# A change to a kernel

A Trainium2 kernel in raw Bass for eight cores. Each change is traced through the code before it is run; then its result is given, and at the end why.

## The inputs

From the reference program:

~~~python
kernel_name = 'mk_recurrent_d1_jaxref_1024_9f5075'
def setup_inputs(seed: int = 0):
    np.random.seed(seed)
    _w = jnp.asarray
    def _L0_attn_setup():
        import jax, jax.numpy as jnp
        import numpy as np
        DECAY_MIN = 0.9
        DECAY_MAX = 0.999
        def _reference_tuple_inner(x, Wq, Wk, Wv, Wo, bo, Wg, bg, decay_param):
            B, L, D = x.shape
            M = Wq.shape[1]
            decay = DECAY_MIN + jax.nn.sigmoid(decay_param) * (DECAY_MAX - DECAY_MIN)
            q = x @ Wq
            k = x @ Wk
            v = x @ Wv
            gates = jax.nn.sigmoid(x @ Wg + bg)[..., 0]
            S0 = jnp.zeros((B, M, M), x.dtype)
            def scan_fn(S, inp):
                q_t, k_t, v_t, g_t = inp
                gk = k_t * g_t[:, None]
                gv = v_t * g_t[:, None]
                S = decay * S + gk[:, :, None] * gv[:, None, :]
                out_t = jnp.einsum('bd,bde->be', q_t, S)
                return (S, out_t)
            S_final, outs = jax.lax.scan(scan_fn, S0, (q.transpose(1, 0, 2), k.transpose(1, 0, 2), v.transpose(1, 0, 2), gates.T))
            outs = outs.transpose(1, 0, 2)
            y = outs @ Wo + bo
            return (y, S_final)
        key = jax.random.key(seed)
        ks = jax.random.split(key, 6)
        B, L, D, M = (8, 4096, 1024, 64)
        s = 0.02
        return {'x': jax.random.normal(ks[0], (B, L, D), jnp.float32), 'Wq': jax.random.normal(ks[1], (D, M), jnp.float32) * s, 'Wk': jax.random.normal(ks[2], (D, M), jnp.float32) * s, 'Wv': jax.random.normal(ks[3], (D, M), jnp.float32) * s, 'Wo': jax.random.normal(ks[4], (M, D), jnp.float32) * s, 'bo': jnp.zeros((D,), jnp.float32), 'Wg': jax.random.normal(ks[5], (D, 1), jnp.float32) * s, 'bg': jnp.zeros((1,), jnp.float32), 'decay_param': jnp.full((1,), 0.5, jnp.float32)}
    _L0_attn_in = _L0_attn_setup()
    def _L0_ffn_setup():
        import jax, jax.numpy as jnp
        import numpy as np
        DIM = 1024
        HIDDEN = 3072
        SCALE = 1.0 / 127.0
        def _dequant(w_int, dtype):
            return w_int.astype(dtype) * jnp.asarray(SCALE, dtype)
        key = jax.random.key(seed)
        k_x, k_g, k_u, k_d = jax.random.split(key, 4)
        x = jax.random.normal(k_x, (4, 2048, DIM), dtype=jnp.float32)
        w_gate = jax.random.randint(k_g, (HIDDEN, DIM), -127, 128, dtype=jnp.int32)
        w_up = jax.random.randint(k_u, (HIDDEN, DIM), -127, 128, dtype=jnp.int32)
        w_down = jax.random.randint(k_d, (DIM, HIDDEN), -127, 128, dtype=jnp.int32)
        return {'x': x, 'w_gate': w_gate, 'w_up': w_up, 'w_down': w_down}
    _L0_ffn_in = _L0_ffn_setup()
    _d = {
        "L0_attn_x": _L0_attn_in["x"],
        "L0_attn_Wq": _L0_attn_in["Wq"],
        "L0_attn_Wk": _L0_attn_in["Wk"],
        "L0_attn_Wv": _L0_attn_in["Wv"],
        "L0_attn_Wo": _L0_attn_in["Wo"],
        "L0_attn_bo": _L0_attn_in["bo"],
        "L0_attn_Wg": _L0_attn_in["Wg"],
        "L0_attn_bg": _L0_attn_in["bg"],
        "L0_attn_decay_param": _L0_attn_in["decay_param"],
        "L0_ffn_w_gate": _L0_ffn_in["w_gate"],
        "L0_ffn_w_up": _L0_ffn_in["w_up"],
        "L0_ffn_w_down": _L0_ffn_in["w_down"],
    }
    _x0 = _d["L0_attn_x"]
    _d["L0_attn_x"] = jax.random.normal(jax.random.fold_in(jax.random.key(seed), 1), (4, 4096, 1024), dtype=_x0.dtype)
    del _x0
    return _d
~~~

## The kernel

This version passes the check below. Parts that the changes do not touch are left out, as marked.

~~~python
import numpy as np
import ml_dtypes
from contextlib import ExitStack
import concourse.bass as bass
import concourse.mybir as mybir
from concourse.bass_utils import run_bass_kernel_spmd
F32 = mybir.dt.float32
F16 = mybir.dt.float16
BF16 = mybir.dt.bfloat16
I32 = mybir.dt.int32
AF = mybir.ActivationFunctionType
OP = mybir.AluOpType
D = 1024
M = 64
H = 3072
N = 2048
NH = N // 2
NCH = N // 128
HCH = NCH // 2
NDC = D // 128
NHC = H // 128
WC = 194
NXS = 4
NGU = 5
NPAIR = NHC // 2
NCST = 64 + 192 + 4 + NCH + 2
QS = float(np.float32(1.0 / 127.0))
HS = 2.0 ** -7
EPS = 1e-5
DECAY_MIN, DECAY_MAX = 0.9, 0.999
SIDE = ("tr", "cw", "kvg", "qkT", "px", "S0", "score", "recur")
PLAIN = [(0, 0), (1, 0), (0, 1), (1, 1)]
DSEQ = [(0, 1), (0, 5), (0, 2), (0, 6), (1, 1), (0, 7), (0, 3), (0, 4), (1, 5), (1, 6), (1, 2), (1, 7), (1, 3), (1, 4)]
DSEQ += [(P, m) for P in range(2, 8) for m in (1, 5, 6, 2, 7, 3, 4)]
def down_stage(half, hooks, norms):
    out = []
    for k, (P, m) in enumerate(DSEQ[28 * half:28 * half + 28]):
        p = P % 4
        sums = lambda *which: [("SD", (P + 1, i)) for i in which] if p < 3 else []
        tail = lambda n: [("dres", (P, n)), ("dst", (P, n))]
        out.append(("dp", (P, m)))
        out += norms.get(k, [])
# ... lines 43 to 75 left out
def stage_order():
# ... lines 77 to 89 left out
    order += [("gate", 3), ("plain", 3), ("up", 3), ("h", 3), ("TS_1", 1), ("kvg", 5), ("kvg_ev", 5),
              ("wd_load", 0), ("wd_load", 1), ("decay_2", 0)]
    slots = [[] for _ in range(4 * NPAIR)]
    slots[4] = [("kvg", 6), ("kvg_ev", 6), ("cw", 0)]
    slots[5] = [("kvg", 7), ("kvg_ev", 7)]
    slots[8] = [("gates_0", 0)]
    slots[10] = [("gates_1", 0)]
    slots[12] = [("kvs_v", 0)]
    slots[16] = [("kvs_k", 0)]
    for i in range(16):
        slots[max(4, 3 + 2 * i)].append(("px_sq", i))
        slots[5 + 2 * i].append(("px", i))
        if i % 2 == 1 and i // 2 + 2 < 8:
            slots[5 + 2 * i].append(("px_load", i // 2 + 2))
    for c in range(HCH):
        slots[10 + 2 * c].append(("qkT", c))
    slots[36] += [("px_gates_0", 0)]
    slots[37] += [("px_gates_1", 0)]
    slots[40] += [("px_gates_2", 0)]
# ... lines 109 to 128 left out
    hooks = {0: [("recur", 4)], 1: [("score", 5), ("mask", 5)], 3: [("recur", 5)], 4: [("score", 6), ("mask", 6)],
             6: [("recur", 6), ("score", 7), ("mask", 7)], 8: [("recur", 7)]}
    hook = lambda k: hooks.setdefault(k, [])
    at = (7, 8, 9, 11, 12, 13, 15, 16)
    norms = {at[j] + 2: [("norm", 8 + j)] for j in range(1, 8)}
# ... lines 134 to 143 left out
    for i in range(4):
        hook(21 + i).append(("T_half", i))
    hook(26).extend([("S_half", 0), ("qkT", 8)])
    hook(27).extend([("S_half", 1), ("qkT", 9)])
    order += down_stage(0, hooks, norms)
    slots = [[] for _ in range(4 * NPAIR)]
    for c in range(2, HCH):
        slots[c].append(("qkT", 8 + c))
    slots[2].append(("gates_0", 1))
    slots[4].append(("gates_1", 1))
    slots[6].append(("kvs_v", 1))
    slots[7].append(("kvs_k", 1))
    for k in range(HCH):
        slots[12 + 3 * k] += [("score", 8 + k), ("mask", 8 + k)]
        slots[14 + 3 * k] += [("recur", 8 + k)]
# ... lines 159 to 168 left out
def build_nc():
    nc = bass.Bass("TRN2", target_bir_lowering=False)
    xpfm = nc.dram_tensor("xpfm", [8, 128, NDC * 256], F32, kind="ExternalInput").ap()
    xtm = nc.dram_tensor("xtm", [N, D], F32, kind="ExternalInput").ap()
    wall = nc.dram_tensor("wall", [128, NDC * WC], F32, kind="ExternalInput").ap()
    wob = nc.dram_tensor("wob", [M + 1, D], F32, kind="ExternalInput").ap()
    wgu = nc.dram_tensor("wgu", [NHC, 128, 2048], I32, kind="ExternalInput").ap()
    wdt = nc.dram_tensor("wdt", [NHC, 128, 1024], I32, kind="ExternalInput").ap()
    cst = nc.dram_tensor("cst", [128, NCST], F32, kind="ExternalInput").ap()
    out = nc.dram_tensor("out", [N, D], F32, kind="ExternalOutput").ap()
    order = stage_order()
    with ExitStack() as stack:
        E_ = stack.enter_context
        sb = lambda name, shape, dt: E_(nc.sbuf_tensor(name, shape, dt))
        xnT = sb("xnT", [128, NDC * NH], F16)
        wd = sb("wd", [128, NHC * 1024], F16)
        hT = sb("hT", [128, NHC * NH], F16)
        gu = [sb(f"gu{i}", [128, 2048], F16) for i in range(NGU)]
        xs = [sb(f"xs{i}", [128, D], F32) for i in range(NXS)]
        xnt_all = sb("xnt_all", [128, 2 * D], F16)
        xpsq_all = sb("xpsq_all", [128, 2 * D], BF16)
        S_w = [sb(f"S_w{i}", [128, 1024], F16) for i in range(4)]
        m5 = [sb(f"m5_{i}", [128, 512], F32) for i in range(2)]
        wa = sb("wa", [128, NDC * WC], BF16)
        wo = sb("wo", [M + 1, D], BF16)
        kv = sb("kv", [128, HCH * 128], BF16)
        kvs = sb("kvs", [128, HCH * 128], BF16)
        kvp = sb("kvp", [128, NCH * 128], BF16)
        qtk = sb("qtk", [128, HCH * 64], BF16)
        qkT = sb("qkT", [M, HCH * 256], BF16)
        outsa = sb("outsa", [M + 1, NH], BF16)
        pt = [sb(f"pt{i}", [128, 128], BF16) for i in range(2)]
        S_bf = [sb(f"S_bf{i}", [M, M], BF16) for i in range(2)]
        sg_all = sb("sg_all", [128, 3 * 512], F32)
        xr = [sb(f"xr{i}", [128, D], F32) for i in range(2)]
        con = sb("con", [128, NCST], F32)
        pw = sb("pw", [128, 4 + NCH], F32)
        cwn = sb("cwn", [128, 129], F32)
        bst = [sb(f"bst{i}", [128, 12], F32) for i in range(2)]
        mv = sb("mv", [128, 2 * NCH], F32)
        ve = sb("ve", [128, NCH], F32)
        rs = sb("rs", [128, NCH], F32)
# ... lines 211 to 214 left out
        t16 = [sb(f"t16_{i}", [128, NCH], F32) for i in range(6)]
        g8 = sb("g8", [128, NCH], F32)
        gw8 = sb("gw8", [128, NCH], F32)
        gd8 = sb("gd8", [128, NCH], F32)
        e8 = [sb(f"e8_{i}", [128, HCH], F32) for i in range(3)]
        econst = sb("econst", [128, 1], F32)
        mhalf = sb("mhalf", [128, 1], F32)
# ... lines 222 to 225 left out
        xpsq = [xpsq_all[:, D * i:D * i + D] for i in range(2)]
        SD_home = [xpsq_all[:].bitcast(F16), kvp[:].bitcast(F16)]
        T_w = [t[:].bitcast(F16) for t in xs]
        xp = [t[:].bitcast(BF16) for t in xr]
        sg = [sg_all[:, 512 * i:512 * i + 512] for i in range(3)]
        id16 = con[:, 0:64].bitcast(F16)
        idb, tril, mean_w = (con[:, 64 * i:64 * i + 64].bitcast(BF16) for i in range(1, 4))
        kbf = con[:, 64:256].bitcast(BF16)
        pexp = con[:, 256:260 + NCH]
        decb, bgb = con[:, 260 + NCH:261 + NCH], con[:, 261 + NCH:262 + NCH]
        bank = [E_(nc.psum_tensor(f"bank{i}", [128, 512], F32)) for i in range(8)]
        W_A, W_B, W_D = bank[4:6], bank[0:2], bank[2:4]
        sem = lambda name: E_(nc.semaphore(name))
# ... lines 239 to 292 left out
        dve_kvp = sem("dve_kvp")
        dve_S0 = sem("dve_S0")
        dve_mask = sem("dve_mask")
        dve_state = sem("dve_state")
# ... lines 297 to 304 left out
        dve_dadd = sem("dve_dadd")
        pool_dec = sem("pool_dec")
        pool_pw = sem("pool_pw")
        pool_rs = sem("pool_rs")
        pool_nb = sem("pool_nb")
        pool_e = sem("pool_e")
        pool_prs = sem("pool_prs")
        pool_pe = sem("pool_pe")
        pool_res = sem("pool_res")
        def x_tile(i):
            if 4 <= i < 8:
                return wd[:, (i + 4) * 2048:(i + 5) * 2048].bitcast(F32)
            return xs[i % NXS][:]
        def x_landed(i):
            return (ld_x[i], 16) if i < 8 else (ld_x[i % NXS], 16 * (i // NXS))
        def xnT_by_act(i):
            return i in (1, 6) or i >= 8
        def xnT_done(i):
            if xnT_by_act(i):
                return act_xnT, sum(xnT_by_act(j) for j in range(i + 1))
            return dve_xnT, sum(not xnT_by_act(j) for j in range(i + 1))
        def read_out(stage, i):
            if stage == "tr":
                return xnT_done(i)
            sem_of = {"cw": dve_cw, "kvg": dve_kvg, "qkT": act_qkT, "px": dve_px, "S0": dve_S0,
                      "score": dve_mask, "recur": dve_state}
            return sem_of[stage], i + 1
# ... lines 332 to 339 left out
        def gu_loads(idx):
            return 16 * (idx // NGU + 1)
        def hcols(hc, n0, n):
            return slice(hc * NH + n0, hc * NH + n0 + n)
        DGROUP = ((0, 0), (1, 1), (0, 1), (1, 0))
        def dprod(P, m):
            return DSEQ.index((P, m)) + 1
# ... lines 347 to 362 left out
        def TD_copy(i, d):
            return bass.AP(hT, 2 * d * NH + (i - 2) * 256, [[NHC * NH, 128], [NH, 2], [1, 256]])
        def TD_copied(P, i):
            return (i == 2 and P in (2, 3)) or (i in (3, 4) and P == 3)
        def wd_cols(hc, dh, n):
            if n == 1:
                return wd[:, hc * 1024 + dh * 512:hc * 1024 + dh * 512 + 512]
            return bass.AP(wd, hc * 1024 + dh * 512, [[NHC * 1024, 128], [1024, n], [1, 512]])
        def td_done(half, i):
            return ((6, 9, 12, 15), (6, 21, 24, 27))[half][i - 1]
        def sd_done(P, i):
            return 18 * (P // 4) + 4 * (P % 4) + 2 + i
        def SD_chunks(i, d, n):
            if i < 3:
                return SD_home[i - 1][:, d * 128:(d + n) * 128]
            return S_w[(2 if i == 3 else 0) + d // 8][:, d % 8 * 128:(d % 8 + n) * 128]
        def res_added(f):
            return (pool_res, f + 1) if f < 16 else (dve_res, f - 15)
        D_A, D_B, D_D = bank[4:6], bank[0], bank[2]
        D_WO = [bank[1], bank[3], bank[1], bank[3]]
        block = stack.enter_context(nc.Block())
        @block.tensor
        def _(pe):
            def gate(k):
                hc, nh = PLAIN[k]
                if nh == 0:
                    pe.wait_ge(ld_gate[hc % NGU], gu_loads(hc))
                if hc == 0:
                    pe.wait_ge(*xnT_done((1, 6)[nh]))
                    pe.wait_ge(*xnT_done(nh * 4 + 3))
                if k >= 3:
                    pe.wait_ge(act_silu, k - 2)
                    pe.wait_ge(dve_h, k - 2)
                for dc in range(NDC):
                    mm = pe.matmul(out=bank[2 * (k % 3)][:], lhsT=gu[hc % NGU][:, dc * 128:(dc + 1) * 128],
                                   rhs=xnT[:, dc * NH + nh * 512:dc * NH + nh * 512 + 512],
                                   start=(dc == 0), stop=(dc == NDC - 1))
                mm.then_inc(pe_gate, 1)
            def up(k):
                hc, nh = PLAIN[k]
                if nh == 0:
                    pe.wait_ge(ld_up[hc % NGU], gu_loads(hc))
                for dc in range(NDC):
                    mm = pe.matmul(out=bank[2 * (k % 3) + 1][:],
                                   lhsT=gu[hc % NGU][:, 1024 + dc * 128:1024 + (dc + 1) * 128],
                                   rhs=xnT[:, dc * NH + nh * 512:dc * NH + nh * 512 + 512],
                                   start=(dc == 0), stop=(dc == NDC - 1))
                mm.then_inc(pe_up, 1)
            def product(out, weight, moving, start):
                for d in range(4):
                    mm = pe.matmul(out=out[:], lhsT=weight(d), rhs=moving(d), start=(start and d == 0),
                                   stop=(d == 3), skip_group_check=True)
                return mm
            def win(k):
# ... lines 417 to 419 left out
                A = lambda m, r, c: lambda d: buf[r - 1][:, m * 1024 + (4 * c - 4 + d) * 128:
                                                         m * 1024 + (4 * c - 3 + d) * 128]
                B = lambda r, c: lambda d: xnT[:, (4 * r - 4 + d) * NH + (c - 1) * 512:
                                               (4 * r - 4 + d) * NH + c * 512]
                S = lambda i, m: lambda d: S_w[i - 1][:, m * 512 + d * 128:m * 512 + (d + 1) * 128]
                T = lambda i: lambda d: T_w[i - 1][:, d * 512:(d + 1) * 512]
                if q == 0:
# ... lines 427 to 429 left out
                    else:
                        pe.wait_ge(act_silu, 4 * g)
                    product(W_A[0], A(0, 1, 1), B(1, 1), True).then_inc(pe_m1, 1)
                    product(W_D[0], S(1, 0), T(1), True).then_inc(pe_m5, 1)
                    if g == NPAIR:
                        pe.wait_ge(act_final, 16)
                        pe.wait_ge(dve_sg, 16)
                    else:
                        pe.wait_ge(dve_h, 4 * g)
                    product(W_A[1], A(1, 1, 1), B(1, 1), True).then_inc(pe_m1, 1)
                    product(W_D[1], S(1, 1), T(1), True).then_inc(pe_m5, 1)
                elif q == 1:
                    pe.wait_ge(dve_S, 4 * w + 2)
                    pe.wait_ge(act_seed, 4 * w + 1)
                    product(W_A[0], S(2, 0), T(2), False).then_inc(pe_m6, 1)
                    product(W_B[0], A(0, 1, 2), B(2, 1), False).then_inc(pe_m2, 1)
                    pe.wait_ge(act_seed, 4 * w + 3)
                    product(W_A[1], S(2, 1), T(2), False).then_inc(pe_m6, 1)
                    product(W_B[1], A(1, 1, 2), B(2, 1), False).then_inc(pe_m2, 1)
                elif q == 2:
                    if first:
                        pe.wait_ge(dve_S, 4 * w + 4)
                    pe.wait_ge(dve_add, 4 * w + 1)
                    product(W_A[0], S(3, 0), T(3), False).then_inc(pe_m7, 1)
                    product(W_D[0], S(4, 0), B(2, 2), False).then_inc(pe_m3, 1)
                    pe.wait_ge(dve_add, 4 * w + 2)
                    product(W_A[1], S(3, 1), T(3), False).then_inc(pe_m7, 1)
                else:
                    if first:
                        pe.wait_ge(dve_T, 4 * half + 4)
                    pe.wait_ge(dve_add, 4 * w + 3)
                    product(W_A[0], A(0, 2, 2), T(4), False).then_inc(pe_m4, 1)
                    product(W_D[1], S(4, 1), B(2, 2), False).then_inc(pe_m3, 1)
                    pe.wait_ge(dve_add, 4 * w + 4)
                    product(W_A[1], A(1, 2, 2), T(4), False).then_inc(pe_m4, 1)
            def dproduct(out, h, w, start, d0=0, d1=12):
                for d in range(d0, d1):
                    mm = pe.matmul(out=out[:], lhsT=h(d), rhs=w(d), start=(start and d == 0),
                                   stop=(d == 11), skip_group_check=True)
                return mm
            def wo_product(P, n):
                r, dh = DGROUP[n]
                f, c = 4 * P + n, 2 * P + r
                if f == 0:
                    pe.wait_ge(ld_wo, 16)
                if f >= 2:
                    pe.wait_ge(dve_sg, f - 1)
                pe.wait_ge(dve_state, c + 1)
                pe.matmul(out=D_WO[n][:], lhsT=outsa[:, c % 8 * 128:(c % 8 + 1) * 128],
                          rhs=wo[:, dh * 512:(dh + 1) * 512], start=True, stop=True).then_inc(pe_wo, 1)
            def dp(P, m):
                half, p = P // 4, P % 4
                hblk = lambda r, c: lambda d: hT[:, hcols(12 * (c - 1) + d, (2 * p + r - 1) * 128, 128)]
                wblk = lambda r: lambda d: wd_cols(12 * (r - 1) + d, r - 1, 1)
                B21 = lambda d: wd_cols(12 + d, 0, 1)
                sums = lambda i: lambda d: SD_chunks(i, d, 1)
                tsum = lambda i: lambda d: TD_copy(i, d) if TD_copied(P, i) else TD_home(half, i, d, 1)
                A = D_A[p % 2]
                if m == 1:
# ... lines 489 to 492 left out
                    if P == 0:
                        pe.wait_ge(ld_wd[0], 16 * 12)
                        pe.wait_ge(ld_wd[1], 16 * 12)
                    mm = dproduct(A, hblk(1, 1), wblk(1), True)
                elif m == 5:
                    if p == 0:
# ... lines 499 to 502 left out
                    pe.wait_ge(dve_SD, sd_done(P, 1))
                    mm = dproduct(D_D, sums(1), tsum(1), True)
                elif m == 6:
                    pe.wait_ge(act_dseed, 2 * P + 1)
# ... lines 507 to 510 left out
                    pe.wait_ge(dve_SD, sd_done(P, 2))
                    mm = dproduct(A, sums(2), tsum(2), False)
                elif m == 2:
                    pe.wait_ge(act_dseed, 2 * P + 1)
                    mm = dproduct(D_B, hblk(1, 2), B21, False)
                elif m == 7:
                    pe.wait_ge(dve_dadd, 2 * P + 1)
# ... lines 518 to 521 left out
                    pe.wait_ge(dve_SD, sd_done(P, 3))
                    mm = dproduct(A, sums(3), tsum(3), False)
                elif m == 3:
                    pe.wait_ge(dve_SD, sd_done(P, 4))
                    mm = dproduct(D_D, sums(4), wblk(2), False)
                else:
                    pe.wait_ge(dve_dadd, 2 * P + 2)
                    if p == 0:
                        pe.wait_ge(dve_TD, td_done(half, 4))
                    elif P == 3:
                        pe.wait_ge(ld_tc[2], 16 * 3)
                    dproduct(A, hblk(2, 2), tsum(4), False, 0, 6)
                    wo_product(P, 3)
                    mm = dproduct(A, hblk(2, 2), tsum(4), False, 6, 12)
                mm.then_inc(pe_dprod, 1)
            pe.wait_ge(ld_const, 16)
            for stage, i in order:
                ps = side_bank.get((stage, i))
                if (stage, i) in side_free:
                    pe.wait_ge(*side_free[stage, i])
                if stage == "warm":
                    for n in range(i):
                        pe.matmul(out=bank[7][:, 0:384], lhsT=idb, rhs=kbf, start=True, stop=True)
                elif stage == "tr":
                    if 4 <= i < 8:
                        pe.wait_ge(*xnT_done(i - 2))
                    pe.wait_ge(act_norm, i + 1)
                    for dc in range(NDC):
                        mm = pe.transpose(out=ps.bitcast(F16)[:, dc * 128:(dc + 1) * 128],
                                          in_=xnt[i % 2][:, dc * 128:(dc + 1) * 128],
                                          identity=id16)
                    mm.then_inc(pe_tr, 1)
                elif stage == "cw":
                    for dc in range(NDC):
                        mm = pe.matmul(out=ps[:, 0:129], lhsT=mean_w,
                                       rhs=wa[:, dc * WC:dc * WC + 129],
                                       start=(dc == 0), stop=(dc == NDC - 1))
                    mm.then_inc(pe_cw, 1)
                elif stage == "kvg":
                    if i == 0:
                        pe.wait_ge(ld_wa, 16)
                    pe.wait_ge(*xnT_done(i))
                    for dc in range(NDC):
                        c0 = dc * NH + (i % 8) * 128
                        mm = pe.matmul(out=ps[:, 0:WC], lhsT=xnT[:, c0:c0 + 128],
                                       rhs=wa[:, dc * WC:(dc + 1) * WC],
                                       start=(dc == 0), stop=(dc == NDC - 1))
                    mm.then_inc(pe_kvg, 1)
                elif stage == "qkT":
                    c = i % 8
                    pe.wait_ge(dve_kvg, i + 1)
                    pe.transpose(out=ps.bitcast(BF16)[0:M, 0:128], in_=qtk[:, c * 64:(c + 1) * 64],
                                 identity=idb)
                    pe.transpose(out=ps.bitcast(BF16)[0:M, 128:256],
                                 in_=kv[:, c * 128:c * 128 + 64],
                                 identity=idb).then_inc(pe_qkT, 1)
                elif stage == "px":
                    t, c0 = i // 2, i % 2 * 1024
                    if i % 2 == 0:
                        pe.wait_ge(ld_xp[t % 2], 16 * (t // 2 + 1))
                    for dc in range(NDC):
                        pe.matmul(out=ps[:, 0:130], lhsT=xp[t % 2][:, c0 + dc * 128:c0 + (dc + 1) * 128],
                                  rhs=wa[:, dc * WC:dc * WC + 130],
                                  start=(dc == 0), stop=(dc == NDC - 1))
                    pe.wait_ge(act_pxsq, i + 1)
                    for dc in range(NDC):
                        mm = pe.matmul(out=ps[:, 130:131], lhsT=xpsq[i % 2][:, dc * 128:(dc + 1) * 128],
                                       rhs=wa[:, 129:130],
                                       start=(dc == 0), stop=(dc == NDC - 1))
                    mm.then_inc(pe_px, 1)
                elif stage == "S0":
                    pe.wait_ge(dve_kvp, 2)
                    for cc in range(NCH):
                        mm = pe.matmul(out=ps[0:M, 0:M], lhsT=kvp[:, cc * 128:cc * 128 + 64],
                                       rhs=kvp[:, cc * 128 + 64:(cc + 1) * 128],
                                       start=(cc == 0), stop=(cc == NCH - 1))
                    mm.then_inc(pe_S0, 1)
                elif stage == "score":
                    c = i % 8
                    pe.wait_ge(act_qkT, i + 1)
                    pe.matmul(out=ps[:, 0:128], lhsT=qkT[:, c * 256 + 128:(c + 1) * 256],
                              rhs=qkT[:, c * 256:c * 256 + 128],
                              start=True, stop=True).then_inc(pe_score, 1)
                elif stage == "recur":
                    c = i % 8
                    pe.wait_ge(dve_mask, i + 1)
                    if c == 0:
                        pe.wait_ge(dve_kvs, i // 8 + 1)
                    if i == 0:
                        pe.wait_ge(dve_S0, 1)
                    else:
                        pe.wait_ge(dve_state, i)
                    v_c = kvs[:, c * 128 + 64:(c + 1) * 128]
                    pe.matmul(out=ps[0:M, 0:128], lhsT=v_c, rhs=pt[i % 2][:], start=True, stop=False)
                    pe.matmul(out=ps[0:M, 0:128], lhsT=S_bf[i % 2][:],
                              rhs=qkT[:, c * 256:c * 256 + 128], start=False, stop=True)
                    pe.matmul(out=ps[0:M, 128:192], lhsT=kvs[:, c * 128:c * 128 + 64], rhs=v_c,
                              start=True, stop=True).then_inc(pe_recur, 1)
                elif stage == "gate":
                    gate(i)
                elif stage == "up":
                    up(i)
                elif stage == "win":
                    win(i)
                elif stage == "dp":
                    dp(*i)
# ... lines 628 to 630 left out
        def _(v):
            def B_blk(r, c):
                return bass.AP(xnT, (4 * r - 4) * NH + (c - 1) * 512, [[NDC * NH, 128], [NH, 4], [1, 512]])
            def A_blk(g, r, c):
                return bass.AP(gu[(2 * g + r - 1) % NGU], (4 * c - 4) * 128,
                               [[2048, 128], [1024, 2], [1, 512]])
            def wait_weights(g, r):
                idx = 2 * g + r - 1
                v.wait_ge(ld_gate[idx % NGU], gu_loads(idx))
                v.wait_ge(ld_up[idx % NGU], gu_loads(idx))
            def S1(g):
                wait_weights(g, 1)
                wait_weights(g, 2)
                v.tensor_tensor(out=S_w[0][:], in0=A_blk(g, 2, 1), in1=A_blk(g, 2, 2),
                                op=OP.add).then_inc(dve_S, 1)
            def S2(g):
                v.wait_ge(dve_S, 4 * (g - 1) + 1)
                v.tensor_tensor(out=S_w[1][:], in0=S_w[0][:], in1=A_blk(g, 1, 1),
                                op=OP.subtract).then_inc(dve_S, 1)
            def S3(g):
                v.tensor_tensor(out=S_w[2][:], in0=A_blk(g, 1, 1), in1=A_blk(g, 2, 1),
                                op=OP.subtract).then_inc(dve_S, 1)
            def S4(g):
                v.wait_ge(dve_S, 4 * (g - 1) + 2)
                v.tensor_tensor(out=S_w[3][:], in0=A_blk(g, 1, 2), in1=S_w[1][:],
                                op=OP.subtract).then_inc(dve_S, 1)
            def h_of(g, r, c, up, silu):
                v.scalar_tensor_tensor(out=hT[:, hcols((2 * g + r - 1) % NHC, (c - 1) * 512, 512)],
                                       in0=up, scalar=QS * HS, in1=silu, op0=OP.mult,
                                       op1=OP.mult).then_inc(dve_h, 1)
            def h_blk(P, r, c, d, n):
                return bass.AP(hT, (12 * (c - 1) + d) * NH + (2 * (P % 4) + r - 1) * 128,
                               [[NHC * NH, 128], [NH, n], [1, 128]])
            def SD_1(P, d, n):
                v.tensor_tensor(out=SD_chunks(1, d, n), in0=h_blk(P, 2, 1, d, n), in1=h_blk(P, 2, 2, d, n),
                                op=OP.add).then_inc(dve_SD, 1)
            def SD_2(P, d, n):
                v.tensor_tensor(out=SD_chunks(2, d, n), in0=SD_chunks(1, d, n), in1=h_blk(P, 1, 1, d, n),
                                op=OP.subtract).then_inc(dve_SD, 1)
            def SD_3(P):
                for d, n in ((0, 8), (8, 4)):
                    op = v.tensor_tensor(out=SD_chunks(3, d, n), in0=h_blk(P, 1, 1, d, n), in1=h_blk(P, 2, 1, d, n),
                                         op=OP.subtract)
                op.then_inc(dve_SD, 1)
            def SD_4(P):
                v.wait_ge(dve_SD, sd_done(P, 2))
                for d, n in ((0, 8), (8, 4)):
                    op = v.tensor_tensor(out=SD_chunks(4, d, n), in0=h_blk(P, 1, 2, d, n), in1=SD_chunks(2, d, n),
                                         op=OP.subtract)
                op.then_inc(dve_SD, 1)
# ... lines 681 to 729 left out
            def add_C12(P):
                v.wait_ge(act_dseed, 2 * P + 2)
                v.wait_ge(pe_dprod, dprod(P, 6))
                v.tensor_tensor(out=D_D[:], in0=D_A[P % 2][:], in1=m5[P % 2][:], op=OP.add).then_inc(dve_dadd, 1)
            def add_C22(P):
                v.wait_ge(pe_dprod, dprod(P, 7))
                v.tensor_tensor(out=m5[P % 2][:], in0=D_A[P % 2][:], in1=m5[P % 2][:],
                                op=OP.add).then_inc(dve_dadd, 1)
            def dfin(P, n):
                r, dh = DGROUP[n]
                f, chunk, cols = 4 * P + n, 2 * P + r, slice(dh * 512, (dh + 1) * 512)
                v.wait_ge(act_final, f + 1)
                v.wait_ge(pe_wo, f + 1)
                v.tensor_tensor(out=sg[f % 3], in0=sg[f % 3], in1=D_WO[n][:], op=OP.mult).then_inc(dve_sg, 1)
                if P >= 4:
                    v.wait_ge(ld_res[r], 16 * (chunk // 2 + 1))
                    v.wait_ge(dve_sg, f + 1)
                    v.tensor_tensor(out=xr[r][:, cols], in0=sg[f % 3], in1=xr[r][:, cols],
                                    op=OP.add).then_inc(dve_res, 1)
            def T_sum(half, i):
                out, in0, in1 = ((T_w[0], B_blk(1, 2), B_blk(1, 1)), (T_w[1], B_blk(2, 2), T_w[0]),
                                 (T_w[2], B_blk(2, 2), B_blk(1, 2)), (T_w[3], B_blk(2, 1), T_w[1]))[i]
                if i in (1, 3):
                    v.wait_ge(dve_T, 4 * half + (1 if i == 1 else 2))
                v.tensor_tensor(out=out, in0=in0, in1=in1, op=OP.subtract).then_inc(dve_T, 1)
# ... lines 755 to 757 left out
            for stage, i in order:
                ps = side_bank.get((stage, i))
                if stage == "stats":
                    v.wait_ge(*x_landed(i))
# ... lines 762 to 769 left out
                elif stage == "ev" and not xnT_by_act(i):
                    v.wait_ge(pe_tr, i + 1)
                    v.tensor_copy(out=bass.AP(xnT, (i % 8) * 128, [[NDC * NH, 128], [NH, NDC], [1, 128]]),
                                  in_=side_bank["tr", i].bitcast(F16)[:]).then_inc(dve_xnT, 1)
                elif stage == "decay_1":
# ... lines 775 to 782 left out
                                    op1=OP.add).then_inc(dve_dcy, 1)
                elif stage == "cw":
                    v.wait_ge(pe_cw, 1)
                    v.tensor_copy(out=cwn[:], in_=ps[:, 0:129]).then_inc(dve_cw, 1)
                elif stage == "kvg_ev":
                    c, ps = i % 8, side_bank["kvg", i]
                    if i == 0:
                        v.wait_ge(pool_pw, 1)
                    v.wait_ge(pe_kvg, i + 1)
                    v.tensor_copy(out=kv[:, c * 128:(c + 1) * 128], in_=ps[:, 0:128])
                    v.tensor_copy(out=zo[:, i:i + 1], in_=ps[:, 128:129])
                    v.tensor_scalar(out=qtk[:, c * 64:(c + 1) * 64], in0=ps[:, 130:194],
                                    scalar1=pw[:, 0:1], scalar2=None,
                                    op0=OP.mult).then_inc(dve_kvg, 1)
                elif stage == "gates_0":
                    v.wait_ge(dve_kvg, 8 * (i + 1))
                    v.wait_ge(ld_const, 16)
                    v.tensor_scalar(out=e8[0][:], in0=zo[:, 8 * i:8 * i + 8], scalar1=bgb,
                                    scalar2=None, op0=OP.add).then_inc(dve_zn, 1)
                elif stage == "gates_1":
                    hs = slice(8 * i, 8 * i + 8)
                    v.wait_ge(pool_e, i + 1)
                    v.tensor_scalar(out=e8[2][:], in0=e8[1][:], scalar1=1.0, scalar2=None,
                                    op0=OP.add).then_inc(dve_gate, 1)
                    v.wait_ge(dve_gate, 3 * i + 1)
                    v.reciprocal(out=g8[:, hs], in_=e8[2][:]).then_inc(dve_gate, 1)
                    v.wait_ge(dve_gate, 3 * i + 2)
                    v.tensor_scalar(out=gw8[:, hs], in0=g8[:, hs], scalar1=pw[:, 1:2], scalar2=None,
                                    op0=OP.mult)
                    v.tensor_scalar(out=gd8[:, hs], in0=g8[:, hs], scalar1=pw[:, 2:3], scalar2=None,
                                    op0=OP.mult).then_inc(dve_gate, 1)
                elif stage in ("kvs_v", "kvs_k"):
                    half_of = lambda t, c0: bass.AP(t, c0, [[HCH * 128, 128], [128, HCH], [1, 64]])
                    per_token = lambda t: bass.AP(t, 8 * i, [[NCH, 128], [1, HCH], [0, 64]])
                    if stage == "kvs_v":
                        v.wait_ge(dve_gate, 3 * i + 3)
                        v.tensor_tensor(out=half_of(kvs, 64), in0=half_of(kv, 64), in1=per_token(g8),
                                        op=OP.mult)
                    else:
                        v.tensor_tensor(out=half_of(kvs, 0), in0=half_of(kv, 0), in1=per_token(gw8),
                                        op=OP.mult).then_inc(dve_kvs, 1)
                elif stage == "px":
                    v.wait_ge(pe_px, i + 1)
                    if i == 0:
                        v.wait_ge(dve_cw, 1)
                    v.tensor_copy(out=su[:, 2 * i:2 * i + 2], in_=ps[:, 129:131]).then_inc(dve_su, 1)
                    v.wait_ge(dve_su, i + 1)
                    v.scalar_tensor_tensor(out=kvp[:, i * 128:(i + 1) * 128], in0=cwn[:, 0:128],
                                           scalar=su[:, 2 * i:2 * i + 1], in1=ps[:, 0:128],
                                           op0=OP.mult, op1=OP.add)
                    v.scalar_tensor_tensor(out=zp[:, i:i + 1], in0=cwn[:, 128:129],
                                           scalar=su[:, 2 * i:2 * i + 1], in1=ps[:, 128:129],
                                           op0=OP.mult, op1=OP.add).then_inc(dve_px, 1)
                elif stage == "px_gates_0":
                    sums = bass.AP(su, 0, [[2 * NCH, 128], [2, NCH]])
                    squares = bass.AP(su, 1, [[2 * NCH, 128], [2, NCH]])
                    v.wait_ge(dve_px, NCH)
                    v.tensor_scalar(out=t16[0][:], in0=sums, scalar1=1.0 / D, scalar2=None,
# ... lines 841 to 872 left out
                                    op=OP.mult).then_inc(dve_pstep, 1)
                elif stage == "px_scale":
                    v.wait_ge(dve_pstep, 9)
                    v_half = bass.AP(kvp, 1024 * i + 64, [[NCH * 128, 128], [128, 8], [1, 64]])
                    v.tensor_tensor(out=v_half, in0=v_half,
                                    in1=bass.AP(t16[5], 8 * i, [[NCH, 128], [1, 8], [0, 64]]),
                                    op=OP.mult).then_inc(dve_kvp, 1)
                elif stage == "S0":
                    v.wait_ge(pe_S0, 1)
                    v.tensor_copy(out=S_bf[0][:], in_=ps[0:M, 0:M]).then_inc(dve_S0, 1)
                elif stage == "mask":
                    v.wait_ge(pe_score, i + 1)
                    v.scalar_tensor_tensor(out=pt[i % 2][:], in0=side_bank["score", i][:, 0:128],
                                           scalar=gd8[:, i:i + 1], in1=tril,
                                           op0=OP.mult, op1=OP.mult).then_inc(dve_mask, 1)
                elif stage == "recur":
                    v.wait_ge(pe_recur, i + 1)
                    c = i % 8
                    if i >= 8:
                        v.wait_ge(pe_wo, i - 7)
                    v.tensor_copy(out=outsa[0:M, c * 128:(c + 1) * 128], in_=ps[0:M, 0:128])
                    v.scalar_tensor_tensor(out=S_bf[1 - i % 2][:], in0=S_bf[i % 2][:],
                                           scalar=pw[0:M, 3:4], in1=ps[0:M, 128:192],
                                           op0=OP.mult, op1=OP.add).then_inc(dve_state, 1)
                elif stage == "h":
                    hc, nh = PLAIN[i]
                    v.wait_ge(act_silu, i + 1)
                    v.wait_ge(pe_up, i + 1)
                    v.scalar_tensor_tensor(out=hT[:, hcols(hc, nh * 512, 512)],
                                           in0=bank[2 * (i % 3) + 1][:], scalar=QS * HS,
                                           in1=sg[i % 2], op0=OP.mult,
# ... lines 904 to 997 left out
        def _(s):
            def dsilu(P, n):
                f = 4 * P + n
                if n == 1:
                    s.wait_ge(dve_dadd, 2 * P + 2)
                else:
                    s.wait_ge(pe_dprod, dprod(P, (2, 0, 3, 4)[n]))
                if f >= 3:
                    s.wait_ge(*res_added(f - 3))
                s.activation(out=sg[f % 3], in_=(D_B, m5[P % 2], D_D, D_A[P % 2])[n][:], func=AF.Silu,
                             scale=QS / HS).then_inc(act_final, 1)
# ... lines 1009 to 1011 left out
            for stage, i in order:
                ps = side_bank.get((stage, i))
                if stage == "norm":
                    s.wait_ge(pool_nb, i + 1)
# ... lines 1016 to 1019 left out
                elif stage == "ev" and xnT_by_act(i):
                    s.wait_ge(pe_tr, i + 1)
                    if i == 8:
                        s.wait_ge(pe_dprod, dprod(1, 6))
                        s.wait_ge(ld_tc[0], 16)
                    s.activation(out=bass.AP(xnT, (i % 8) * 128, [[NDC * NH, 128], [NH, NDC], [1, 128]]),
                                 in_=side_bank["tr", i].bitcast(F16)[:], func=AF.Copy).then_inc(act_xnT, 1)
                elif stage == "qkT":
                    c = i % 8
                    s.wait_ge(pe_qkT, i + 1)
                    s.activation(out=qkT[:, c * 256:(c + 1) * 256], in_=ps.bitcast(BF16)[0:M, 0:256],
                                 func=AF.Copy).then_inc(act_qkT, 1)
                elif stage == "px_sq":
                    t = i // 2
                    if i % 2 == 0:
                        s.wait_ge(ld_xp[t % 2], 16 * (t // 2 + 1))
                    if i >= 2:
                        s.wait_ge(pe_px, i - 1)
                    s.activation(out=xpsq[i % 2], in_=xp[t % 2][:, i % 2 * 1024:i % 2 * 1024 + 1024],
                                 func=AF.Square).then_inc(act_pxsq, 1)
# ... lines 1040 to 1088 left out
                elif stage == "tcopy_act":
                    s.wait_ge(pe_dprod, dprod(0, 4))
                    s.dma_start(out=bass.AP(hT, 0, [[NHC * NH, 128], [NH, 24], [1, 256]]),
                                in_=TD_home(0, 2, 0, 12)).then_inc(ld_tc[0], 16)
        @block.gpsimd
        def _(g):
            def load_gate(idx):
                g.dma_start(out=gu[idx % NGU][:, 0:1024],
                            in_=wgu[idx % NHC][:, 0:1024]).then_inc(ld_gate[idx % NGU], 16)
            def load_up(idx):
                g.dma_start(out=gu[idx % NGU][:, 1024:2048],
                            in_=wgu[idx % NHC][:, 1024:2048]).then_inc(ld_up[idx % NGU], 16)
            for stage, i in order:
# ... lines 1102 to 1112 left out
                    g.tensor_tensor(out=dtmp[0][:], in0=econst[:], in1=decb,
                                    op=OP.pow).then_inc(pool_dec, 1)
                elif stage == "decay_1":
                    g.wait_ge(dve_dcy, 3)
                    g.tensor_tensor(out=pw[:, 0:4], in0=bass.AP(dcy, 0, [[1, 128], [0, 4]]),
                                    in1=pexp[:, 0:4], op=OP.pow).then_inc(pool_pw, 1)
                elif stage == "decay_2":
                    g.tensor_tensor(out=pw[:, 4:4 + NCH], in0=bass.AP(dcy, 0, [[1, 128], [0, NCH]]),
                                    in1=pexp[:, 4:4 + NCH], op=OP.pow).then_inc(pool_pw, 1)
                elif stage == "stats":
                    g.wait_ge(dve_ve, i + 1)
                    g.tensor_tensor(out=rs[:, i:i + 1], in0=ve[:, i:i + 1], in1=mhalf[:],
                                    op=OP.pow).then_inc(pool_rs, 1)
                    g.wait_ge(pool_rs, i + 1)
                    g.tensor_scalar(out=nb[:, i:i + 1], in0=mv[:, 2 * i:2 * i + 1], scalar1=rs[:, i:i + 1],
                                    scalar2=-1.0, op0=OP.mult, op1=OP.mult).then_inc(pool_nb, 1)
                elif stage == "gates_0":
                    g.wait_ge(dve_zn, i + 1)
                    g.tensor_tensor(out=e8[1][:], in0=bass.AP(econst, 0, [[1, 128], [0, HCH]]),
                                    in1=e8[0][:], op=OP.pow).then_inc(pool_e, 1)
                elif stage == "px_gates_0":
                    g.wait_ge(dve_pve, 1)
                    g.tensor_tensor(out=t16[2][:], in0=t16[1][:],
                                    in1=bass.AP(mhalf, 0, [[1, 128], [0, NCH]]),
                                    op=OP.pow).then_inc(pool_prs, 1)
                elif stage == "px_gates_1":
                    g.wait_ge(dve_pzn, 1)
                    g.tensor_tensor(out=t16[4][:], in0=bass.AP(econst, 0, [[1, 128], [0, NCH]]),
                                    in1=t16[0][:], op=OP.pow).then_inc(pool_pe, 1)
                elif stage == "px_load":
# ... lines 1143 to 1185 left out
        def _(y):
            for stage, i in order:
# ... lines 1188 to 1206 left out
                elif stage == "tcopy":
                    y.wait_ge(pe_dprod, dprod(i, 4))
                    homes = {1: [(0, 4), (4, 4), (8, 1), (9, 1), (10, 1), (11, 1)], 2: [(0, 4), (4, 4), (8, 4)]}[i]
                    for d, n in homes:
                        y.dma_start(out=bass.AP(hT, 2 * d * NH + i * 256, [[NHC * NH, 128], [NH, 2 * n], [1, 256]]),
                                    in_=TD_home(0, i + 2, d, n)).then_inc(ld_tc[i], 16)
            y.wait_ge(st_out[0], 32 * 8)
            y.wait_ge(st_out[1], 32 * 8)
    return nc
_CACHE = {}
def _get_nc():
    if "nc" not in _CACHE:
        nc = build_nc()
        nc.finalize()
        _CACHE["nc"] = nc
    return _CACHE["nc"]
# ... lines 1223 to 1295 left out
~~~

## The check

Each version is built for the chip and then run in the instruction-level simulator with its race detector on. The run must end, and the outputs must be finite and agree with the reference within bounds. A version can fail by a data race, a semaphore race, a deadlock, NaN or inf, wrong values, a read of memory that it has not written, or a refusal by the build. The simulator fills memory that was never written with NaN and refuses most reads of bytes that still belong to an earlier tile. The race detector takes semaphore waits and drains, with what follows from them, as order. Queue order serves between TensorE's matmuls and transposes, except in the row-tile case below; on another engine it does not order a compute instruction's write after an earlier compute instruction's read, whatever the distance. It also counts as data races, when nothing orders them, two engines on one PSUM bank and 32-partition quadrant, reads included; two matmuls from different row tiles of one tiling mode into one bank and quadrant; and two Pool instructions in which different Q7 cores both read or both write the same 16 partitions, the cores being counted from each operand's start partition. A wait on an engine's compute instruction covers its earlier compute instructions. Most reads of SBUF or PSUM bytes last written under another tensor's name are refused, padding included.

## Change 1, to the kernel above

~~~diff
--- before.py
+++ after.py
@@ -96,6 +96,7 @@
     slots[10] = [("gates_1", 0)]
     slots[12] = [("kvs_v", 0)]
     slots[16] = [("kvs_k", 0)]
+    slots[18] = [("zeros", 0)]
     for i in range(16):
         slots[max(4, 3 + 2 * i)].append(("px_sq", i))
         slots[5 + 2 * i].append(("px", i))
@@ -192,13 +193,13 @@
         wa = sb("wa", [128, NDC * WC], BF16)
         wo = sb("wo", [M + 1, D], BF16)
         kv = sb("kv", [128, HCH * 128], BF16)
-        kvs = sb("kvs", [128, HCH * 128], BF16)
+        kvs = sb("kvs", [128, HCH * 128 + 64], BF16)
         kvp = sb("kvp", [128, NCH * 128], BF16)
         qtk = sb("qtk", [128, HCH * 64], BF16)
-        qkT = sb("qkT", [M, HCH * 256], BF16)
+        qkT = sb("qkT", [128, HCH * 256], BF16)
         outsa = sb("outsa", [M + 1, NH], BF16)
         pt = [sb(f"pt{i}", [128, 128], BF16) for i in range(2)]
-        S_bf = [sb(f"S_bf{i}", [M, M], BF16) for i in range(2)]
+        S_bf = [sb(f"S_bf{i}", [128, 128], BF16) for i in range(2)]
         sg_all = sb("sg_all", [128, 3 * 512], F32)
         xr = [sb(f"xr{i}", [128, D], F32) for i in range(2)]
         con = sb("con", [128, NCST], F32)
@@ -311,6 +312,7 @@
         pool_prs = sem("pool_prs")
         pool_pe = sem("pool_pe")
         pool_res = sem("pool_res")
+        pool_zero = sem("pool_zero")
         def x_tile(i):
             if 4 <= i < 8:
                 return wd[:, (i + 4) * 2048:(i + 5) * 2048].bitcast(F32)
@@ -570,10 +572,9 @@
                 elif stage == "qkT":
                     c = i % 8
                     pe.wait_ge(dve_kvg, i + 1)
-                    pe.transpose(out=ps.bitcast(BF16)[0:M, 0:128], in_=qtk[:, c * 64:(c + 1) * 64],
-                                 identity=idb)
-                    pe.transpose(out=ps.bitcast(BF16)[0:M, 128:256],
-                                 in_=kv[:, c * 128:c * 128 + 64],
+                    pe.transpose(out=ps.bitcast(BF16)[:, 0:128],
+                                 in_=bass.AP(qtk, c * 64, [[HCH * 64, 128], [0, 2], [1, 64]]), identity=idb)
+                    pe.transpose(out=ps.bitcast(BF16)[:, 128:256], in_=kv[:, c * 128:(c + 1) * 128],
                                  identity=idb).then_inc(pe_qkT, 1)
                 elif stage == "px":
                     t, c0 = i // 2, i % 2 * 1024
@@ -592,12 +593,14 @@
                 elif stage == "S0":
                     pe.wait_ge(dve_kvp, 2)
                     for cc in range(NCH):
-                        mm = pe.matmul(out=ps[0:M, 0:M], lhsT=kvp[:, cc * 128:cc * 128 + 64],
+                        mm = pe.matmul(out=ps[:, 0:M], lhsT=kvp[:, cc * 128:(cc + 1) * 128],
                                        rhs=kvp[:, cc * 128 + 64:(cc + 1) * 128],
                                        start=(cc == 0), stop=(cc == NCH - 1))
                     mm.then_inc(pe_S0, 1)
                 elif stage == "score":
                     c = i % 8
+                    if i == 0:
+                        pe.wait_ge(pool_zero, 4)
                     pe.wait_ge(act_qkT, i + 1)
                     pe.matmul(out=ps[:, 0:128], lhsT=qkT[:, c * 256 + 128:(c + 1) * 256],
                               rhs=qkT[:, c * 256:c * 256 + 128],
@@ -611,11 +614,12 @@
                         pe.wait_ge(dve_S0, 1)
                     else:
                         pe.wait_ge(dve_state, i)
-                    v_c = kvs[:, c * 128 + 64:(c + 1) * 128]
-                    pe.matmul(out=ps[0:M, 0:128], lhsT=v_c, rhs=pt[i % 2][:], start=True, stop=False)
-                    pe.matmul(out=ps[0:M, 0:128], lhsT=S_bf[i % 2][:],
+                    pe.matmul(out=ps[:, 0:128], lhsT=kvs[:, c * 128 + 64:(c + 1) * 128 + 64], rhs=pt[i % 2][:],
+                              start=True, stop=False)
+                    pe.matmul(out=ps[:, 0:128], lhsT=S_bf[i % 2][:],
                               rhs=qkT[:, c * 256:c * 256 + 128], start=False, stop=True)
-                    pe.matmul(out=ps[0:M, 128:192], lhsT=kvs[:, c * 128:c * 128 + 64], rhs=v_c,
+                    pe.matmul(out=ps[:, 128:192], lhsT=kvs[:, c * 128:(c + 1) * 128],
+                              rhs=kvs[:, c * 128 + 64:(c + 1) * 128],
                               start=True, stop=True).then_inc(pe_recur, 1)
                 elif stage == "gate":
                     gate(i)
@@ -812,14 +816,14 @@
                     v.tensor_scalar(out=gd8[:, hs], in0=g8[:, hs], scalar1=pw[:, 2:3], scalar2=None,
                                     op0=OP.mult).then_inc(dve_gate, 1)
                 elif stage in ("kvs_v", "kvs_k"):
-                    half_of = lambda t, c0: bass.AP(t, c0, [[HCH * 128, 128], [128, HCH], [1, 64]])
+                    half_of = lambda t, c0, pad=0: bass.AP(t, c0, [[HCH * 128 + pad, 128], [128, HCH], [1, 64]])
                     per_token = lambda t: bass.AP(t, 8 * i, [[NCH, 128], [1, HCH], [0, 64]])
                     if stage == "kvs_v":
                         v.wait_ge(dve_gate, 3 * i + 3)
-                        v.tensor_tensor(out=half_of(kvs, 64), in0=half_of(kv, 64), in1=per_token(g8),
+                        v.tensor_tensor(out=half_of(kvs, 64, 64), in0=half_of(kv, 64), in1=per_token(g8),
                                         op=OP.mult)
                     else:
-                        v.tensor_tensor(out=half_of(kvs, 0), in0=half_of(kv, 0), in1=per_token(gw8),
+                        v.tensor_tensor(out=half_of(kvs, 0, 64), in0=half_of(kv, 0), in1=per_token(gw8),
                                         op=OP.mult).then_inc(dve_kvs, 1)
                 elif stage == "px":
                     v.wait_ge(pe_px, i + 1)
@@ -879,7 +883,8 @@
                                     op=OP.mult).then_inc(dve_kvp, 1)
                 elif stage == "S0":
                     v.wait_ge(pe_S0, 1)
-                    v.tensor_copy(out=S_bf[0][:], in_=ps[0:M, 0:M]).then_inc(dve_S0, 1)
+                    v.wait_ge(pool_zero, 4)
+                    v.tensor_copy(out=S_bf[0][0:M, 0:M], in_=ps[0:M, 0:M]).then_inc(dve_S0, 1)
                 elif stage == "mask":
                     v.wait_ge(pe_score, i + 1)
                     v.scalar_tensor_tensor(out=pt[i % 2][:], in0=side_bank["score", i][:, 0:128],
@@ -891,7 +896,7 @@
                     if i >= 8:
                         v.wait_ge(pe_wo, i - 7)
                     v.tensor_copy(out=outsa[0:M, c * 128:(c + 1) * 128], in_=ps[0:M, 0:128])
-                    v.scalar_tensor_tensor(out=S_bf[1 - i % 2][:], in0=S_bf[i % 2][:],
+                    v.scalar_tensor_tensor(out=S_bf[1 - i % 2][0:M, 0:M], in0=S_bf[i % 2][0:M, 0:M],
                                            scalar=pw[0:M, 3:4], in1=ps[0:M, 128:192],
                                            op0=OP.mult, op1=OP.add).then_inc(dve_state, 1)
                 elif stage == "h":
@@ -1027,7 +1032,7 @@
                 elif stage == "qkT":
                     c = i % 8
                     s.wait_ge(pe_qkT, i + 1)
-                    s.activation(out=qkT[:, c * 256:(c + 1) * 256], in_=ps.bitcast(BF16)[0:M, 0:256],
+                    s.activation(out=qkT[0:M, c * 256:(c + 1) * 256], in_=ps.bitcast(BF16)[0:M, 0:256],
                                  func=AF.Copy).then_inc(act_qkT, 1)
                 elif stage == "px_sq":
                     t = i // 2
@@ -1119,6 +1124,11 @@
                 elif stage == "decay_2":
                     g.tensor_tensor(out=pw[:, 4:4 + NCH], in0=bass.AP(dcy, 0, [[1, 128], [0, NCH]]),
                                     in1=pexp[:, 4:4 + NCH], op=OP.pow).then_inc(pool_pw, 1)
+                elif stage == "zeros":
+                    g.memset(kvs[:, HCH * 128:HCH * 128 + 64], 0.0).then_inc(pool_zero, 1)
+                    for t in S_bf:
+                        g.memset(t[:], 0.0).then_inc(pool_zero, 1)
+                    g.memset(qkT[M:128, :], 0.0).then_inc(pool_zero, 1)
                 elif stage == "stats":
                     g.wait_ge(dve_ve, i + 1)
                     g.tensor_tensor(out=rs[:, i:i + 1], in0=ve[:, i:i + 1], in1=mhalf[:],
~~~

### Trace

**Step 1. The diff, hunk by hunk.**
- `slots[18] = [("zeros", 0)]` adds a stage in the first windowed half.
- `kvs` goes from 1024 to 1088 columns. `qkT` goes from 64 to 128 partitions. Each `S_bf` goes from [64,64] to [128,128].
- A semaphore `pool_zero` is added.
- PE `qkT`: both transposes now fill 128 output partitions. The first reads `qtk` through a step-0 dimension `[0, 2]`; the second reads all 128 columns of a `kv` chunk.
- PE `S0`: `lhsT` is a full `kvp` chunk and the output is `ps[:, 0:M]`.
- PE `score`: waits `pool_zero >= 4` at i=0 and contracts over 128 partitions.
- PE `recur`: three matmuls with full 128-column weights.
- DVE `kvs_v`/`kvs_k`: the row pitch of `kvs` becomes 1088.
- DVE `S0`: waits `pool_zero >= 4` and writes `S_bf[0][0:M, 0:M]`. DVE `recur` is limited to `[0:M, 0:M]`.
- ACT `qkT` writes `qkT[0:M, ...]`.
- Pool `zeros`: four memsets, on the `kvs` pad, `S_bf[0]`, `S_bf[1]` and `qkT[64:128]`, each incrementing `pool_zero`.

**Step 2. Space.** Growth is 128 B for `kvs` and 2 × 128 B for `S_bf`, 384 B per partition. The large buffers are `xnT` 16384, `wd` 49152, `hT` 49152, `gu` 20480, `xs` 16384, `xnt_all` 4096, `xpsq_all` 4096, `S_w` 8192 and `m5` 4096, together 172032. Adding `wa` 3104, `wo` 2048, `kv` 2048, `kvs` 2176, `kvp` 4096, `qtk` 1024, `qkT` 4096, `outsa` 2048, `pt` 512, `S_bf` 512, `sg_all` 6144 and `xr` 8192 gives 208032. `con` 1112, `pw` 80, `cwn` 516 and the printed small ones (about 1030) give about 210772. The Trainium skill's SBUF page leaves about 208 KiB usable. Some 2000 B remain for the few tensors in lines 211 to 214 and 222 to 225, whose visible uses (`zo`, `zp`, `su`, `nb`, `dcy`, `dtmp`) are 128 B or less each. It fits on these figures.

**Step 3. The pitch and pad of `kvs`.** The APs use `HCH * 128 + pad` = 1088, matching the tensor. For c=0 the `v` weights are columns 64:192, which is v of chunk 0 and k of chunk 1. For c=3 they are 448:576. For c=7 they are 960:1088, the last 64 from the memset. `kvs_k` writes every k half before `dve_kvs`, and c==0 waits `dve_kvs >= i // 8 + 1`. DVE writes reach at most column 1023, so the pad survives the second half. Does `kvs_v` of half 1 overwrite a chunk still being read? DVE `recur` 7 waits `pe_recur >= 8` earlier on its own queue, which closes it.

**Step 4. Values in the widened contraction.** Score sums partitions 0..127 of `qkT`; rows 64..127 are zero once memset, so they contribute 0. In `recur`, `S_bf` rows 64..127 are zero as well, against zero `qkT` rows. Columns 64..127 only affect output partitions 64..127, which nobody reads: DVE takes `ps[0:M, ...]`. In `S0` the additional output rows are v·v products and are not read either. Numerically nothing changes in rows 0..63.

**Step 5. The transposes.** The `qtk` AP has row pitch 512, offset `c * 64`, and repeats 64 columns twice, giving 128 output partitions. A source that repeats is finite and written by `kvg_ev`. `kv[:, c*128:(c+1)*128]` is entirely written by the copy of `ps[:, 0:128]`, and `dve_kvg` on the last of the three operations covers it. The output bytes are columns 0..255 in bf16 of the same bank, on both partition halves; `side_free` gates the bank. The Trainium skill does not say that a stationary operand may not have two free dimensions. No printed line refuses it.

**Step 6. Who writes the zeros before the first read?** The count is 1 + 2 + 1 = 4, equal to both waits. PE waits at score 0, and `recur` 0 follows it through `dve_mask`, so `S_bf[1]`, the `kvs` pad and the `qkT` rows are all covered. The DVE wait orders the `S_bf[0]` memset before the S0 copy, and the later `S_bf[1]` writes too. ACT's `qkT` copies from slot 10 on touch partitions 0..63, disjoint from the memset's 64..127. The memsets have no waits; the position of score 0 is in left-out lines, and nothing printed closes a cycle. Only one engine increments `pool_zero`, and both waits need the final value, so no semaphore race follows.

**Step 7. The four memsets as neighbours on Pool.** Their partition ranges are:
- `kvs[:, 1024:1088]`: partitions 0..127, start 0;
- `S_bf[0][:]` and `S_bf[1][:]`: partitions 0..127, start 0;
- `qkT[M:128, :]`: partitions 64..127, start 64.

The check counts Q7 cores from each operand's start partition. With start 0, core 4 writes 64..79, core 5 writes 80..95, core 6 writes 96..111 and core 7 writes 112..127. With start 64, core 0 writes 64..79, core 1 writes 80..95, core 2 writes 96..111 and core 3 writes 112..127. Thus the `S_bf[1]` memset and the `qkT` memset write the same 16-partition groups from different cores.

Is anything ordering them? The stage contains `g.memset(t[:], 0.0).then_inc(pool_zero, 1)` followed by `g.memset(qkT[M:128, :], 0.0).then_inc(pool_zero, 1)`, with no `g.wait_ge(pool_zero, 3)`. The Trainium skill's GPSIMD page states that consecutive Pool instructions are not a barrier between Q7 cores: a core starts its share of the next one as soon as its own share is done. Core 0 can be in the `qkT` memset while core 4 is still in `S_bf[1]`.

The bytes differ, being separate tensors. The check's rule, however, names two Pool instructions whose different cores both write the same 16 partitions, and does not ask for the same bytes. The pair meets it.

**Step 8. Later Pool neighbours.** `px_gates_0` writes `t16[2]` on 128 partitions after `dve_pve`, a chain of DVE px work in which no printed line waits on `pool_zero` before DVE `S0`. It may form a second unordered pair with the start-64 memset. The other printed Pool compute instructions start at partition 0, so the pair is new with this change.

**Step 9. Weighing.** Values, counts, space, initialisation and the cross-engine order all close. The remaining finding is the start-64 memset directly behind start-0 memsets on Pool with no wait, present on every schedule because it lies in the instruction stream itself. The less certain doubt is builder acceptance of the step-0 stationary operand. The forecast is a data race reported between Pool memsets in the `zeros` stage.

Verdict before the run: it fails with a data race (chance of passing: 17 in 100).

### Result

The version was refused by the build.

~~~text
AssertionError: matmul: the stationary operand (lhsT) lowers to [[512, 128], [0, 2], [1, 64]], which must be a [K, M] pattern with exactly one free dimension (got 3 dims including the partition dim); slice or rearrange lhsT so its free dims merge (the compiler back end: "RHS AP can only have one free dimension")
  line 1298, in kernel: nc = _get_nc()
  line 1229, in _get_nc: nc = build_nc()
  line 386, in build_nc: @block.tensor
  line 575, in _: pe.transpose(out=ps.bitcast(BF16)[:, 0:128],
~~~

## Trying a fix

The build refuses the first transpose of `qkT`. Its `in_` is the stationary operand, and `[[512, 128], [0, 2], [1, 64]]` has two free dimensions; steps 0 and 1 cannot merge. The diff's `bass.AP(qtk, c * 64, ...)` line set this off. A repair must supply 128 adjacent written columns whose first 64 are chunk c. Storing chunks in reverse puts chunk c at `(7 - c) * 64`, with chunk c-1 behind it; c=0 needs one 64-column pad, 128 B, against 1024 B for doubled chunks. Only output rows 64..127 take the neighbour, and nobody reads them. The refusal also hid step 7's Pool pair: the start-64 memset needs a wait for count 3 before it, and one for 4 behind it for step 8's neighbours.

~~~diff
--- before.py
+++ after.py
@@ -196,5 +196,5 @@
         kvs = sb("kvs", [128, HCH * 128 + 64], BF16)
         kvp = sb("kvp", [128, NCH * 128], BF16)
-        qtk = sb("qtk", [128, HCH * 64], BF16)
+        qtk = sb("qtk", [128, HCH * 64 + 64], BF16)
         qkT = sb("qkT", [128, HCH * 256], BF16)
         outsa = sb("outsa", [M + 1, NH], BF16)
@@ -574,5 +574,5 @@
                     pe.wait_ge(dve_kvg, i + 1)
                     pe.transpose(out=ps.bitcast(BF16)[:, 0:128],
-                                 in_=bass.AP(qtk, c * 64, [[HCH * 64, 128], [0, 2], [1, 64]]), identity=idb)
+                                 in_=qtk[:, (7 - c) * 64:(9 - c) * 64], identity=idb)
                     pe.transpose(out=ps.bitcast(BF16)[:, 128:256], in_=kv[:, c * 128:(c + 1) * 128],
                                  identity=idb).then_inc(pe_qkT, 1)
@@ -796,5 +796,8 @@
                     v.tensor_copy(out=kv[:, c * 128:(c + 1) * 128], in_=ps[:, 0:128])
                     v.tensor_copy(out=zo[:, i:i + 1], in_=ps[:, 128:129])
-                    v.tensor_scalar(out=qtk[:, c * 64:(c + 1) * 64], in0=ps[:, 130:194],
+                    if i == 0:
+                        v.tensor_scalar(out=qtk[:, 512:576], in0=ps[:, 130:194],
+                                        scalar1=pw[:, 0:1], scalar2=None, op0=OP.mult)
+                    v.tensor_scalar(out=qtk[:, (7 - c) * 64:(8 - c) * 64], in0=ps[:, 130:194],
                                     scalar1=pw[:, 0:1], scalar2=None,
                                     op0=OP.mult).then_inc(dve_kvg, 1)
@@ -1129,5 +1132,7 @@
                     for t in S_bf:
                         g.memset(t[:], 0.0).then_inc(pool_zero, 1)
+                    g.wait_ge(pool_zero, 3)
                     g.memset(qkT[M:128, :], 0.0).then_inc(pool_zero, 1)
+                    g.wait_ge(pool_zero, 4)
                 elif stage == "stats":
                     g.wait_ge(dve_ve, i + 1)
~~~

The slice has one free dimension of 128. Transpose i reads only chunk i and chunk i-1 or the pad, all covered by `dve_kvg >= i + 1`. Rewrites in half 1 wait for `pe_kvg` at 9 or more, likely behind transpose 7 in PE order. The Pool waits cannot close a cycle, since the memsets depend on nothing. Remaining risks are 128 B more of space and left-out lines that may gate banks or use `qtk`; they look small. Chance of passing: 84 in 100.

The patched version passed the check.

The run confirms that the one-free-dimension slice builds and passes; it was not made on a chip. No run tested the Pool waits alone, so that hazard is unproven by runs. "128 adjacent written columns" is stricter than the message, which asks for "exactly one free dimension". Calling transpose 7 "likely" earlier guesses at left-out lines. The patch cures the refusal, keeps the change, and gives up 128 B and one DVE operation.

## Why change 1 failed

A transpose computes `in.T @ identity`, so its `in_` falls under the builder's rule for the stationary operand. These two free dimensions would merge only if the outer step were equal to the inner count times the inner step, here 64 × 1 = 64. Before the change `in_=qtk[:, c * 64:(c + 1) * 64]` was a plain slice of one run, so the rule was met.

On a chip. The build refuses this version, so no program exists and nothing reaches a chip.

The trace in hindsight. Step 5 went wrong. It copied out the step-0 pattern and named its two free dimensions, but never checked whether they merge into one, and closed with "No printed line refuses it", taking the absence of a rule as permission. Step 9 kept it as the "less certain doubt" and ranked a race above it, although a refusal by the build comes before any race can be reported.

The printed code showed the shape: the other printed transposes and matmuls take weights with one free dimension.

Steps 7 and 8 describe a second hazard: a start-64 memset of `qkT` with no wait between it and start-0 Pool writes. In the failing version that was not run. The patched version does not have it: `g.wait_ge(pool_zero, 3)` stands before that memset and `g.wait_ge(pool_zero, 4)` after it. The byte sums in step 2 hold on recount.

To carry over. When a change widens a transpose or matmul by repeating or striding its `in_` or `lhsT`, write out the lowered pattern and check that the free dimensions merge into one, as the builder demands of the stationary operand. Settle such a doubt about an operand before ranking any race, since the build is met first.
